# A change to a kernel

A Trainium2 kernel in raw Bass. Each change is traced through the code before it is run; then its result is given, and at the end why.

## The inputs

From the reference program:

~~~python
kernel_name = 'mk_flamingo_gated_d1_seqx_r8_d8fb70'
~~~

The reference program's inputs, by name, type and shape:

~~~text
x: float32 [8, 256, 128]
ctx_1024: float32 [8, 1601, 128]
g_xattn: float32 [1]
g_ffn: float32 [1]
L0_xattn_Wq: float32 [128, 128]
L0_xattn_Wkv: float32 [16, 128]
L0_xattn_Wc: float32 [128, 128]
L0_ffn_router_w: float32 [32, 128]
L0_ffn_router_bias: float32 [32]
L0_ffn_gate_w: float32 [32, 128, 128]
L0_ffn_up_w: float32 [32, 128, 128]
L0_ffn_down_w: float32 [32, 128, 128]
L0_ffn_sgate_w: float32 [512, 128]
L0_ffn_sup_w: float32 [512, 128]
L0_ffn_sdown_w: float32 [128, 512]
~~~

## The kernel

This version passes the check below. Parts that the changes do not touch are left out, as marked.

~~~python
import concourse.bass as bass
from concourse import mybir
from contextlib import ExitStack
F32, BF16, F16, U32 = mybir.dt.float32, mybir.dt.bfloat16, mybir.dt.float16, mybir.dt.uint32
ALU, ACT, AX = mybir.AluOpType, mybir.ActivationFunctionType, mybir.AxisListType
B, L, D, M = 8, 256, 128, 1601
H, DH = 16, 8
LT = L // 128
CHUNK = [401, 400, 400, 400]
CSTART = [0, 401, 801, 1201]
NSTACK = 48
EPS = 1e-5
NT = B * L // 128
E, K, HID = 32, 4, 128
SHC = 4
NDENSE = NT * K
# ... lines 17 to 22 left out
        self.per, self.const = per, const
# ... lines 24 to 31 left out
        self.it, self.c = it, c
    def on(self, stage):
        return 0 <= self.c - stage < B if self.it is None else True
    def b(self, stage):
        return Count(2, self.c - stage)
    def half(self, stage):
        return Count(1, (self.c - stage) // 2)
    def par(self, stage):
        return (self.c - stage) % 2
    def value(self, count):
        if self.it is None:
            return count.const
        return self.it * count.per + count.const
    def wait(self, eng, sem, count):
        if self.it is None and count.const <= 0:
            return
        assert count.const > 0, (sem, count.const)
        eng.wait_ge(sem, self.value(count))
def build(nc, x, ctx_rows, ctx_t, wq_t, wk_rep, wv_t, wc_t, kmask, g_xattn, g_ffn, table, router_t, router_bias,
          gate_up_t, down_t, sgate_t, sup_t, sdown_t, out):
    ctx = ExitStack()
    with ctx:
# ... lines 54 to 65 left out
        ident = sb("ident", [128, 128])
        wq_sb, wkr_sb, wv_sb, wc_sb = sb("wq_sb", [D, D]), sb("wkr_sb", [D, NSTACK]), sb("wv_sb", [D, DH]), sb("wc_sb", [D, D])
# ... lines 68 to 70 left out
        tgx = sb("tgx", [128, 1])
        x_in = sb("x_in", [128, B * LT, D])
        stats = sb("stats", [128, LT, 6])
        mean_var = sb("mean_var", [128, LT, 2])
        var_eps = sb("var_eps", [128, LT])
        rstd = sb("rstd", [128, LT])
        xn = sb("xn", [128, LT, D])
        xn_t = sb("xn_t", [D, L])
        q_t = sb("q_t", [D, 2, L])
# ... lines 80 to 82 left out
        ctx_sb = wide[:, 0:2 * M].rearrange("p (b m) -> p b m", b=2)
        score_sb = wide[:, 2 * M:4 * M].rearrange("p (t m) -> p t m", t=LT)
        top8 = sb("top8", [128, LT, 8])
        top_at = sb("top_at", [128, LT, 8], U32)
        row_base = sb("row_base", [128, 1], U32)
        row_at = sb("row_at", [128, LT, 1], U32)
        mem = sb("mem", [128, LT, D])
        mem_t = sb("mem_t", [D, L])
# ... lines 91 to 99 left out
        row_max = sb("row_max", [128, 2, LT, H])
        neg_max = sb("neg_max", [128, LT, H])
# ... lines 102 to 104 left out
        att_raw = sb("att_raw", [128, 2, 512])
# ... lines 106 to 108 left out
        att_t = sb("att_t", [D, L])
        stats2 = sb("stats2", [128, LT, 6])
        mean_var2 = sb("mean_var2", [128, LT, 2])
        var_eps2 = sb("var_eps2", [128, LT])
        rstd2 = sb("rstd2", [128, LT])
        x2 = sb("x2", [128, LT, D])
        x2_t = sb("x2_t", [D, L])
        x2_all = sb("x2_all", [D, B * L])
        logits = sb("logits", [128, NT, E])
        router_sb, bias_sb = sb("router_sb", [D, E]), sb("bias_sb", [128, E])
# ... lines 119 to 124 left out
        at = 0
# ... lines 126 to 129 left out
        expert_no, tile_limit, token_no, part_no, dense_no, row_no, triangle = views
        tri_bf, ones_bf = sb("tri_bf", [128, 128], BF16), sb("ones_bf", [128, 128], BF16)
        rows_f16 = sb("rows_f16", [128, 128 + NDENSE], F16)
# ... lines 133 to 166 left out
        ffn_loaded, x2_stored = sem("ffn_loaded"), sem("x2_stored")
        dve_ln2, var2_ready, rstd2_ready, x2_ready = sem("dve_ln2"), sem("var2_ready"), sem("rstd2_ready"), sem("x2_ready")
        x2_t_done, x2_t_ready, logit_done, logit_ready = sem("x2_t_done"), sem("x2_t_ready"), sem("logit_done"), sem("logit_ready")
        ring = ps("ring", [128, 4, 512])
        lg = ps("lg", [128, 2, 512])
        pv = ps("pv", [128, 512])
        misc = ps("misc", [128, 512])
        consts_loaded, ident_ready, presets, row_base_set = sem("consts_loaded"), sem("ident_ready"), sem("presets"), sem("row_base_set")
        tanh_ready = sem("tanh_ready")
        waits_passed = sem("waits_passed")
        x_loaded, ctx_loaded = sem("x_loaded"), sem2("ctx_loaded")
        q_written = sem2("q_written")
        q_max_loaded, q_exp_loaded = sem2("q_max_loaded"), sem2("q_exp_loaded")
        shift_loaded = sem("shift_loaded")
        mem_gathered = [sem("mem_gathered0"), sem("mem_gathered1")]
        att_written, att_loaded = sem("att_written"), sem("att_loaded")
        dve_ln, dve_argmax, dve_k, dve_shift, dve_out = sem("dve_ln"), sem("dve_argmax"), sem("dve_k"), sem("dve_shift"), sem("dve_out")
        var_ready, rstd_ready, xn_ready, xn_t_done, xn_t_ready = sem("var_ready"), sem("rstd_ready"), sem("xn_ready"), sem("xn_t_done"), sem("xn_t_ready")
        q_done, q_ready, q_split = sem("q_done"), sem("q_ready"), sem("q_split")
        score_done, score_copied, argmax_read, row_ready = sem("score_done"), sem("score_copied"), sem("argmax_read"), sem("row_ready")
        mem_t_done, mem_t_ready, kv_done, v_ready, k_ready = sem("mem_t_done"), sem("mem_t_ready"), sem("kv_done"), sem("v_ready"), sem("k_ready")
        kv_kept = sem("kv_kept")
        max_done, max_reduced = sem("max_done"), sem("max_reduced")
        neg_ready, shift_t_done, shift_ready = sem("neg_ready"), sem("shift_t_done"), sem("shift_ready")
        exp_mm, exp_done, pv_done, pv_copied = sem("exp_mm"), sem("exp_done"), sem("pv_done"), sem("pv_copied")
        att_ready, out_done, x1_ready = sem("att_ready"), sem("out_done"), sem("x1_ready")
        NL, NA, NK_, NS_, NO = 6, 8, 4, 3, 4
        def passed(eng, st):
            if st.it is not None:
                eng.sem_inc(waits_passed, 1)
        class Chain:
            def __init__(self, eng, st, sm, stage, per):
                self.eng, self.st, self.sm, self.base, self.per, self.n = eng, st, sm, st.b(stage) * per, per, 0
            def link(self, ins, wait=True):
                self.n += 1
                ins.then_inc(self.sm, 1)
                if wait:
                    self.wait()
            def wait(self):
                self.st.wait(self.eng, self.sm, self.base + self.n)
                passed(self.eng, self.st)
            def end(self):
                assert self.n == self.per, self.n
        def dram_batch(ap, st, stage):
            return ap[bass.ds(st.value(st.b(stage)), 1)]
        def load_ctx(sp, st, stage):
            p = st.par(stage)
            st.wait(sp, score_done, st.b(stage) * 8 - 8)
            passed(sp, st)
            sp.dma_start(ctx_sb[:, p], dram_batch(ctx_t, st, stage).rearrange("o d m -> (o d) m")).then_inc(ctx_loaded[p], 16)
        def sp_step(sp, st):
            if st.on(4):
                st.wait(sp, att_written, st.b(4) * 64 + 64)
# ... lines 220 to 223 left out
            if st.on(1):
                p = st.par(1)
                st.wait(sp, q_written[p], st.half(1) * 48 + 48)
                passed(sp, st)
                st.wait(sp, max_done, st.b(1) * 16 - 16)
                passed(sp, st)
                a = dram_batch(q_scr, st, 1).rearrange("o s dd h l -> (o s dd) (h l)")
                sp.dma_start(q_max[0:24, p], a).then_inc(q_max_loaded[p], 16)
                sp.dma_start(q_max[24:40, p], a[0:16]).then_inc(q_max_loaded[p], 16)
                sp.dma_start(q_max[40:48, p], a[0:8]).then_inc(q_max_loaded[p], 16)
            if st.on(0):
                load_ctx(sp, st, 0)
            if st.on(3):
                p = st.par(3)
                st.wait(sp, shift_ready, st.b(3) * 2 + 2)
                passed(sp, st)
                sp.dma_start(q_exp[NSTACK:NSTACK + 1, p], shift_hi[:, :]).then_inc(shift_loaded, 16)
                sp.dma_start(q_exp[NSTACK + 1:NSTACK + 2, p], shift_lo[:, :]).then_inc(shift_loaded, 16)
            if st.on(2):
                p = st.par(2)
                st.wait(sp, q_max_loaded[p], st.half(2) * 48 + 48)
# ... lines 245 to 247 left out
                sp.dma_start(q_exp[0:NSTACK, p], q_max[:, p]).then_inc(q_exp_loaded[p], 16)
            if st.on(0):
# ... lines 250 to 252 left out
                for s in range(3):
                    sp.dma_start(a[:, s].rearrange("o dd h l -> (o h) dd l"), q_parts[:, s]).then_inc(q_written[st.par(0)], 16)
            if st.on(4):
                st.wait(sp, x2_ready, st.b(4) * LT + LT)
                passed(sp, st)
                sp.dma_start(dram_batch(x2_scr.rearrange("(b n) d -> b n d", b=B), st, 4).rearrange("o (t p) d -> p (o t) d", p=128),
                             x2[:, :, :]).then_inc(x2_stored, 16)
            if st.on(3):
                st.wait(sp, pv_copied, st.b(3) * 2 + 2)
                passed(sp, st)
                a = dram_batch(att_scr, st, 3)
                for j in range(4):
                    sp.dma_start(a[:, j].rearrange("o c n -> (o c) n"), att_raw[32 * j:32 * j + 16].rearrange("p r n -> p (r n)")).then_inc(att_written, 16)
        def pool_step(pool, st):
            if st.on(0):
                st.wait(pool, var_ready, st.b(0) + 1)
                nc.gpsimd.tensor_tensor(rstd[:, :], var_eps[:, :], expo[:, :], ALU.pow).then_inc(rstd_ready, 1)
            if st.on(2):
                p = st.par(2)
                st.wait(pool, k_ready, st.b(2) + 1)
                st.wait(pool, v_ready, st.b(2) + 1)
                st.wait(pool, exp_mm, st.b(2) * 16 - 16)
                passed(pool, st)
                nc.gpsimd.tensor_copy(k_exp[0:NSTACK, p], k_max[:, p]).then_inc(kv_kept, 1)
                st.wait(pool, pv_done, st.b(2) * 2 - 2)
                passed(pool, st)
                nc.gpsimd.tensor_copy(v_aug[:, p, :, 0:DH], v_raw[:, p]).then_inc(kv_kept, 1)
            if st.on(1):
                for t in range(LT):
                    st.wait(pool, row_ready, st.b(1) * LT + t + 1)
                    st.wait(pool, mem_t_done, st.b(1))
                    passed(pool, st)
                    nc.gpsimd.indirect_dma_start(
                        out=mem[:, t], out_offset=None, in_=ctx_rows,
                        in_offset=bass.IndirectOffsetOnAxis(ap=row_at[:, t], axis=0)).then_inc(mem_gathered[t], 16)
            if st.on(4):
                st.wait(pool, var2_ready, st.b(4) + 1)
                nc.gpsimd.tensor_tensor(rstd2[:, :], var_eps2[:, :], expo[:, :], ALU.pow).then_inc(rstd2_ready, 1)
            if st.on(0):
                p = st.par(0)
                st.wait(pool, q_ready, st.b(0) + 1)
                if st.it is None:
                    st.wait(pool, q_written[1 - p], Count(0, 48 * ((st.c + 1) // 2)) if p == 1 else Count(0, 48 * (st.c // 2)))
                else:
                    st.wait(pool, q_written[1 - p], (st.half(0) + p) * 48)
                q = q_t[:, p]
                passed(pool, st)
                nc.gpsimd.tensor_copy(q_parts[:, 0], q).then_inc(q_split, 1)
                st.wait(pool, q_split, st.b(0) * 4 + 1)
                nc.gpsimd.tensor_tensor(q_rest[:, 0], q, q_parts[:, 0], ALU.subtract).then_inc(q_split, 1)
                st.wait(pool, q_split, st.b(0) * 4 + 2)
                passed(pool, st)
# ... lines 305 to 342 stand in the diff
        def exp_fill(pe, st, n):
            p = st.par(3)
            c, j = n // 2, n % 2
            st.wait(pe, exp_done, st.b(3) * 16 + n - 1)
            nc.tensor.matmul(lg[:, n % 2], k_exp[:, p, 128 * j:128 * j + 128], q_exp[:, p, 512 * c:512 * c + 512],
                             start=True, stop=True).then_inc(exp_mm, 1)
        def pv_round(pe, st, r):
            p = st.par(3)
            st.wait(pe, kv_kept, st.b(3) * 2 + 2)
            st.wait(pe, exp_done, st.b(3) * 16 + 8 * r + 8)
            st.wait(pe, pv_copied, st.b(3) * 2 + r)
            for j in range(LT):
                for g in range(4):
                    c = 4 * r + g
# ... lines 357 to 460 stand in the diff
            if n % 8 == 0:
# ... lines 462 to 595 stand in the diff
                keys = misc[0:NSTACK, 0:L]
                st.wait(dve, kv_done, st.b(1) + 1)
                st.wait(dve, kv_kept, st.b(1) * 2 - 2)
                nc.vector.tensor_copy(v_raw[:, p], misc[:, L:L + LT * DH].rearrange("p (j v) -> p j v", v=DH)).then_inc(v_ready, 1)
                ch.link(nc.vector.tensor_copy(k_work[:, 0], keys))
                ch.link(nc.vector.scalar_tensor_tensor(k_rest[:, :], k_work[:, 0], kmask_sb[:, 0:1], keys, ALU.mult, ALU.add))
                ch.link(nc.vector.tensor_copy(k_work[:, 1], k_rest[:, :]))
                ch.end()
# ... lines 604 to 609 stand in the diff
            with eng.Fori(0, (B - STAGES + 1) // 2) as it:
                for u in range(2):
                    step(eng, Step(it, STAGES - 1 + u))
            for c in range(B, B + STAGES - 1):
                step(eng, Step(None, c))
        routed = sem("routed")
        exp_ready, mask_ready, rank_done, onehots_ready, slot_done = (
            sem("exp_ready"), sem("mask_ready"), sem("rank_done"), sem("onehots_ready"), sem("slot_done"))
        slot_ready, items_ready, items_loaded, pos_ready = sem("slot_ready"), sem("items_ready"), sem("items_loaded"), sem("pos_ready")
        sh_done, sh_silu, sh_hid, sh_out, sh_copied = sem("sh_done"), sem("sh_silu"), sem("sh_hid"), sem("sh_out"), sem("sh_copied")
        rows_gathered = [sem(f"rows_gathered{i}") for i in range(4)]
        xs_done, xs_copied = sem("xs_done"), sem("xs_copied")
# ... lines 622 to 627 left out
        xs_bank = [pv, misc]
        token_named, pos_named = sem("token_named"), sem("pos_named")
        def bc(ap, axis, shape):
            return ap.unsqueeze(axis).broadcast_to(shape)
        def softmax_and_top(dve):
# ... lines 633 to 638 left out
            ex = onehot.rearrange("p t k e -> p (t k e)")[:, 0:NT * E].rearrange("p (t e) -> p t e", e=E)
            dve.wait_ge(logit_ready, B)
            step(nc.vector.tensor_reduce(top1, logits[:, :], AX.X, ALU.max))
            step(nc.vector.tensor_tensor(logits[:, :], logits[:, :], bc(top1, 2, [128, NT, E]), ALU.subtract))
            dve.wait_ge(exp_ready, 1)
            step(nc.vector.tensor_reduce(total, logits[:, :], AX.X, ALU.add))
            step(nc.vector.reciprocal(inv, total))
            step(nc.vector.tensor_tensor(logits[:, :], logits[:, :], bc(inv, 2, [128, NT, E]), ALU.mult))
            for t in range(NT):
                ins = nc.vector.max(top_p[:, t], logits[:, t])
            step(ins)
            for t in range(NT):
                ins = nc.vector.max_index(top_e[:, t], top_p[:, t], logits[:, t])
            step(ins)
            step(nc.vector.tensor_copy(top_f[:, :], top_e[:, :, 0:K]))
            step(nc.vector.tensor_tensor(onehot, bc(bc(expert_no, 1, [128, NT, E]), 2, [128, NT, K, E]),
                                         bc(top_f[:, :], 3, [128, NT, K, E]), ALU.is_equal))
            step(nc.vector.tensor_reduce(mask[:, :], onehot.rearrange("p t k e -> p t e k"), AX.X, ALU.max))
            dve.sem_inc(mask_ready, 1)
            step(nc.vector.tensor_reduce(four, top_p[:, :, 0:K], AX.X, ALU.add))
# ... lines 659 to 703 left out
            nc.vector.tensor_copy(slot_token[:, :], misc[:, 0:NDENSE]).then_inc(slot_ready, 1)
# ... lines 705 to 707 left out
        def pe_route(pe):
# ... lines 709 to 713 left out
            for t in range(NT):
                last = nc.tensor.matmul(lg[:, 1, 0:E], ones_bf[:, :], mask[:, t], start=(t == 0), stop=(t == NT - 1))
            last.then_inc(rank_done, 1)
            for n in range(NDENSE):
                pe.wait_ge(onehots_ready, n + 1)
                last = nc.tensor.matmul(misc[:, 0:NDENSE], onehot_r[:, n], onehot_g[:, n], start=(n == 0), stop=(n == NDENSE - 1))
            last.then_inc(slot_done, 1)
        def pe_shared(pe, n):
# ... lines 722 to 734 left out
            for t in range(4):
                for c in range(SHC):
                    last = nc.tensor.matmul(pv[:, 128 * t:128 * t + 128], hid_s[:, c, 128 * t:128 * t + 128], sdown_sb[:, c],
# ... lines 738 to 756 left out
        def pe_xs(pe, n, u, first):
# ... lines 758 to 760 left out
            for g in range(4):
                last = nc.tensor.transpose(xs_bank[u][:, 128 * g:128 * g + 128], gathered[:, u, g], ident[:, :])
# ... lines 763 to 783 left out
        def pe_gate_up(pe, q, b, first, experts):
# ... lines 785 to 787 left out
            for w in range(2):
                e = experts[w]
                last = nc.tensor.matmul(ring[:, b, 256 * w:256 * w + 256], x_item[:, b, w], gu_sb[:, bass.ds(e, 1)].rearrange("p o n -> p (o n)"),
                                        start=True, stop=True)
            last.then_inc(gu_done, 1)
        def pe_transpose_hid(pe, q, b, first, experts):
# ... lines 794 to 796 left out
            for w in range(2):
                last = nc.tensor.transpose(ring[:, 2 + b, 128 * w:128 * w + 128], hid[:, b, w], ident[:, :])
            last.then_inc(hid_t_done, 1)
        def pe_down(pe, q, b, first, experts):
# ... lines 801 to 803 left out
            for w in range(2):
                e = experts[w]
                last = nc.tensor.matmul(lg[:, b, 128 * w:128 * w + 128], hid_t[:, b, w], down_sb[:, bass.ds(e, 1)].rearrange("p o n -> p (o n)"),
                                        start=True, stop=True)
            last.then_inc(y_done, 1)
        def dve_item_x(dve, q, b, first, rows):
            if not first:
                dve.wait_ge(gu_done, q - 1)
            for w in range(2):
                last = nc.vector.tensor_copy(x_item[:, b, w], xs_t[:, bass.ds(rows[w], 128)])
# ... lines 814 to 841 left out
        def run_items(eng, parts, engine=None, column=0, top=0, group=None, chase=False):
            back = max(lag for _, lag in parts)
            def turn(j, groups, wait):
                start, peeled = (0, True) if isinstance(j, int) and j == 0 else (2 * back, False)
                values = item_values(engine, j * 8 - start, 8 + start, column, top) if engine else None
                for s in range(4):
                    if wait:
                        eng.wait_ge(xs_copied, j * 2 + (s // 2 + 1))
                    for f, lag in parts:
                        if peeled and s < lag:
                            continue
                        at = start + 2 * (s - lag)
# ... lines 854 to 868 left out
            if back:
                values = item_values(engine, ITEMS - 2 * back, 2 * back, column, top) if engine else None
                for s in range(back):
                    for f, lag in parts:
                        if s < lag:
                            at = 2 * back + 2 * (s - lag)
# ... lines 875 to 887 left out
        def dve_mix(dve, n, u, first):
# ... lines 889 to 897 left out
            nc.vector.scalar_tensor_tensor(result[:, u].unsqueeze(1), mix[:, u].unsqueeze(1), tgf[:, :],
                                           x_in[:, bass.ds(n, 1)], ALU.mult, ALU.add).then_inc(result_ready, 1)
# ... lines 900 to 913 left out
        def _(sp):
# ... lines 915 to 917 left out
            for dst, src in ((gx, g_xattn), (gf, g_ffn), (bias_sb, router_bias)):
                sp.dma_start(dst[:, :], src.rearrange("(o a) -> o a", o=1).broadcast_to([128, dst.shape[1]])).then_inc(consts_loaded, 16)
            for b in range(B):
                sp.dma_start(x_in[:, b * LT:(b + 1) * LT], x[b].rearrange("(t p) d -> p t d", p=128)).then_inc(x_loaded, 16)
# ... lines 922 to 929 left out
            sp.wait_ge(x2_stored, 16 * B + 1)
# ... lines 931 to 933 left out
        def _(pool):
            nc.gpsimd.memset(ident[:, :], 0.0).then_inc(ident_ready, 1)
# ... lines 936 to 943 left out
            nc.gpsimd.memset(xs_t[:, NDENSE * 128:NDENSE * 128 + 128], 0.0).then_inc(pad_zeroed, 1)
            pool.wait_ge(presets, 4)
            run(nc.gpsimd, pool, pool_step)
            pool.wait_ge(x2_stored, 16 * B + 1)
# ... lines 948 to 950 left out
            with pool.Fori(1, NDENSE // 8) as it:
                for u in range(2):
                    pool_rows(pool, it * 2 + u, u, False)
# ... lines 954 to 958 left out
        def _(act):
            act.dma_start(tab[:, :], table).then_inc(ffn_loaded, 16)
            act.dma_start(sgate_sb[:, :], sgate_t.rearrange("d (c h) -> d c h", c=SHC)).then_inc(ffn_loaded, 16)
            act.dma_start(sup_sb[:, :], sup_t.rearrange("d (c h) -> d c h", c=SHC)).then_inc(ffn_loaded, 16)
            act.dma_start(sdown_sb[:, :], sdown_t.rearrange("(c h) d -> h c d", c=SHC)).then_inc(ffn_loaded, 16)
            act.dma_start(gu_sb[:, :], gate_up_t).then_inc(ffn_loaded, 16)
            act.dma_start(down_sb[:, :], down_t).then_inc(ffn_loaded, 16)
            act.wait_ge(consts_loaded, 144)
            nc.scalar.activation(tgx[:, :], gx[:, :], ACT.Tanh).then_inc(tanh_ready, 1)
# ... lines 968 to 970 left out
            nc.scalar.activation(logits[:, :], logits[:, :], ACT.Exp).then_inc(exp_ready, 1)
            act_shared(act, 0)
            with act.Fori(1, NT // 4) as it:
                act_shared(act, it)
            run_items(act, [(act_silu, 0), (act_hid_t, 1), (act_y, 2)], group=act_xs)
        @block.tensor
        def _(pe):
# ... lines 978 to 980 left out
            run(nc.tensor, pe, pe_step)
            pe_route(pe)
            pe.wait_ge(ffn_loaded, 96)
            pe_shared(pe, 0)
            with pe.Fori(1, NT // 4) as it:
                pe_shared(pe, it)
            pe.wait_ge(sh_copied, NT // 4)
            pe.wait_ge(items_loaded, 32)
            run_items(pe, [(pe_gate_up, 0), (pe_transpose_hid, 1), (pe_down, 2)], mybir.EngineType.PE, 0, E - 1, group=pe_xs)
        @block.vector
        def _(dve):
# ... lines 992 to 1006 stand in the diff
                dve_shared(dve, it)
            dve.wait_ge(pad_zeroed, 1)
            dve.wait_ge(items_loaded, 32)
            run_items(dve, [(dve_hid, 2), (dve_item_x, 0)], mybir.EngineType.DVE, 1, NDENSE * 128, chase=True)
            dve.wait_ge(sh_copied, NT // 4)
            quads(dve, dve_mix)
def kernel(**inp):
    import numpy as np
    import concourse.bacc as bacc
    from concourse.bass_utils import run_bass_kernel_spmd
    f = {k: np.ascontiguousarray(v) for k, v in inp.items()}
# ... lines 1018 to 1026 left out
    table = np.concatenate([row(E), row(NT, 128), row(NT, 128) + part, part, row(NDENSE), row(128),
                            np.triu(np.ones((128, 128), np.float32), 1)], 1)
    gate, up, down = (f["L0_ffn_" + n] for n in ("gate_w", "up_w", "down_w"))
    arrays = {
        "x": f["x"], "ctx_rows": ctx_in.reshape(B * M, D), "ctx_t": ctx_in.transpose(0, 2, 1), "wq_t": f["L0_xattn_Wq"].T,
# ... lines 1032 to 1044 left out
~~~

## The check

Each version is built for the chip and then run in the instruction-level simulator with its race detector on. The run must end, and the outputs must be finite and agree with the reference within bounds. A version can fail by a data race, a semaphore race, a deadlock, NaN or inf, wrong values, a read of memory that it has not written, or a refusal by the build. The simulator fills memory that was never written with NaN and refuses most reads of bytes that still belong to an earlier tile.

## Change 1, to the kernel above

~~~diff
--- before.py
+++ after.py
@@ -305,38 +305,17 @@
                 nc.gpsimd.tensor_copy(q_parts[:, 1], q_rest[:, 0]).then_inc(q_split, 1)
                 st.wait(pool, q_split, st.b(0) * 4 + 3)
                 nc.gpsimd.tensor_tensor(q_parts[:, 2], q_rest[:, 0], q_parts[:, 1], ALU.subtract).then_inc(q_split, 1)
-        def score_tile(pe, st, t):
-            p = st.par(1)
-            for c, (at, n) in enumerate(zip(CSTART, CHUNK)):
-                if t == 0:
-                    st.wait(pe, max_reduced, st.b(3) * 16 + 12 + c + 1) if st.it is not None or st.c >= 3 else None
-                    if st.it is None and st.c < 3:
-                        st.wait(pe, score_copied, st.b(1) * 8 - 3 + c)
-                elif st.on(2):
-                    st.wait(pe, max_reduced, st.b(2) * 16 + c + 1)
-                else:
-                    st.wait(pe, score_copied, st.b(1) * 8 + c + 1)
-                nc.tensor.matmul(ring[:, c, 0:n], q_t[:, p, 128 * t:128 * t + 128], ctx_sb[:, p, at:at + n],
-                                 start=True, stop=True).then_inc(score_done, 1)
+        def score_fill(pe, st, i):
+            p, t, c = st.par(1), i // 4, i % 4
+            st.wait(pe, score_copied, st.b(1) * 8 + i - 1)
+            nc.tensor.matmul(ring[:, i % 2, 0:CHUNK[c]], q_t[:, p, 128 * t:128 * t + 128], ctx_sb[:, p, CSTART[c]:CSTART[c] + CHUNK[c]],
+                             start=True, stop=True).then_inc(score_done, 1)
         def max_fill(pe, st, n):
-            p = st.par(2)
-            k = n % 4
-            t, hp = n // 8, n % 8
-            if n < 4:
-                if st.on(1):
-                    st.wait(pe, score_copied, st.b(1) * 8 + k + 1)
-                else:
-                    st.wait(pe, max_reduced, st.b(2) * 16 - 4 + k + 1)
-            elif n < 8:
-                if st.on(1):
-                    st.wait(pe, score_copied, st.b(1) * 8 + 4 + k + 1)
-                else:
-                    st.wait(pe, max_reduced, st.b(2) * 16 + n - 4 + 1)
-            else:
-                st.wait(pe, max_reduced, st.b(2) * 16 + n - 4 + 1)
+            p, t, hp = st.par(2), n // 8, n % 8
+            st.wait(pe, max_reduced, st.b(2) * 16 + n - 1)
             for w in range(2):
                 h = 2 * hp + w
-                last = nc.tensor.matmul(ring[:, k, 256 * w:256 * w + 256],
+                last = nc.tensor.matmul(ring[:, 2 + n % 2, 256 * w:256 * w + 256],
                                         q_max[:, p, h * L + 128 * t:h * L + 128 * t + 128], k_max[:, p],
                                         start=True, stop=True)
             last.then_inc(max_done, 1)
@@ -357,104 +336,132 @@
                     last = nc.tensor.matmul(pv[32 * g:32 * g + 32], v_aug[:, p, j], probs[:, j, 512 * c:512 * c + 512],
                                             start=(j == 0), stop=(j == LT - 1))
             last.then_inc(pv_done, 1)
-        def pe_step(pe, st):
+        def pe_scores(pe, st, span):
             if st.on(1):
-                p = st.par(1)
-                st.wait(pe, q_ready, st.b(1) + 1)
-                st.wait(pe, ctx_loaded[p], st.half(1) * 16 + 16)
-                score_tile(pe, st, 0)
+                if span[0] == 0:
+                    st.wait(pe, q_ready, st.b(1) + 1)
+                    st.wait(pe, ctx_loaded[st.par(1)], st.half(1) * 16 + 16)
+                for i in range(*span):
+                    score_fill(pe, st, i)
+        def pe_max(pe, st, span):
+            if st.on(2):
+                if span[0] == 0:
+                    st.wait(pe, k_ready, st.b(2) + 1)
+                    st.wait(pe, q_max_loaded[st.par(2)], st.half(2) * 48 + 48)
+                for n in range(*span):
+                    max_fill(pe, st, n)
+        def pe_exp(pe, st, span):
+            if st.on(3):
+                if span[0] == 0:
+                    st.wait(pe, shift_loaded, st.b(3) * 32 + 32)
+                    st.wait(pe, q_exp_loaded[st.par(3)], st.half(3) * 16 + 16)
+                    st.wait(pe, kv_kept, st.b(3) * 2 + 1)
+                for n in range(*span):
+                    exp_fill(pe, st, n)
+        def misc_free(pe, st, use):
+            readers = [(3, shift_ready, 2), (0, xn_t_ready, 1), (0, q_ready, 1), (4, x1_ready, LT), (1, mem_t_ready, 1),
+                       (1, k_ready, 1), (4, x2_t_ready, 2), (4, logit_ready, 1)]
+            for n in range(use - 1, -1, -1):
+                stage, sm, per = readers[n]
+                if st.on(stage):
+                    st.wait(pe, sm, st.b(stage) * per + per)
+                    return
+        def pe_shift(pe, st):
             if st.on(3):
                 st.wait(pe, neg_ready, st.b(3) + 1)
+                misc_free(pe, st, 0)
                 for t in range(LT):
                     last = nc.tensor.transpose(misc[0:H, 128 * t:128 * t + 128], neg_max[:, t], ident[:, :])
                 last.then_inc(shift_t_done, 1)
+        def pe_xn(pe, st):
             if st.on(0):
                 st.wait(pe, xn_ready, st.b(0) * LT + LT)
-                st.wait(pe, shift_ready, st.b(3) * 2 + 2) if st.on(3) else None
+                misc_free(pe, st, 1)
                 for t in range(LT):
                     last = nc.tensor.transpose(misc[:, 128 * t:128 * t + 128], xn[:, t], ident[:, :])
                 last.then_inc(xn_t_done, 1)
-            if st.on(2):
-                p = st.par(2)
-                st.wait(pe, k_ready, st.b(2) + 1)
-                st.wait(pe, q_max_loaded[p], st.half(2) * 48 + 48)
-                for n in range(4):
-                    max_fill(pe, st, n)
+        def pe_q(pe, st):
+            if st.on(0):
+                misc_free(pe, st, 2)
+                nc.tensor.matmul(misc[:, 0:L], wq_sb[:, :], xn_t[:, :], start=True, stop=True).then_inc(q_done, 1)
+        def pe_out(pe, st):
+            if st.on(4):
+                st.wait(pe, att_ready, st.b(4) + 1)
+                misc_free(pe, st, 3)
+                for t in range(LT):
+                    last = nc.tensor.matmul(misc[:, 128 * t:128 * t + 128], att_t[:, 128 * t:128 * t + 128], wc_sb[:, :],
+                                            start=True, stop=True)
+                last.then_inc(out_done, 1)
+        def pe_mem(pe, st):
             if st.on(1):
-                score_tile(pe, st, 1)
-            if st.on(0):
-                st.wait(pe, xn_t_ready, st.b(0) + 1)
-                nc.tensor.matmul(misc[:, 0:L], wq_sb[:, :], xn_t[:, :], start=True, stop=True).then_inc(q_done, 1)
-            if st.on(3):
-                p = st.par(3)
-                st.wait(pe, shift_loaded, st.b(3) * 32 + 32)
-                st.wait(pe, q_exp_loaded[p], st.half(3) * 16 + 16)
-                st.wait(pe, kv_kept, st.b(3) * 2 + 1)
-            for n in range(12):
-                if st.on(3):
-                    exp_fill(pe, st, n)
-                if st.on(2):
-                    max_fill(pe, st, 4 + n)
-                if n == 3 and st.on(4):
-                    st.wait(pe, att_ready, st.b(4) + 1)
-                    if st.on(0):
-                        st.wait(pe, q_ready, st.b(0) + 1)
-                    elif st.on(3):
-                        st.wait(pe, shift_ready, st.b(3) * 2 + 2)
-                    for t in range(LT):
-                        last = nc.tensor.matmul(misc[:, 128 * t:128 * t + 128], att_t[:, 128 * t:128 * t + 128], wc_sb[:, :],
-                                                start=True, stop=True)
-                    last.then_inc(out_done, 1)
-                if n == 9 and st.on(3):
-                    pv_round(pe, st, 0)
-            if st.on(4):
-                st.wait(pe, x2_ready, st.b(4) * LT + LT)
-                for t in range(LT):
-                    last = nc.tensor.transpose(misc[:, 128 * t:128 * t + 128], x2[:, t], ident[:, :])
-                last.then_inc(x2_t_done, 1)
-            if st.on(1):
-                if st.on(4):
-                    st.wait(pe, x2_t_ready, st.b(4) * 2 + 2)
-                elif st.on(0):
-                    st.wait(pe, q_ready, st.b(0) + 1)
-                elif st.on(3):
-                    st.wait(pe, shift_ready, st.b(3) * 2 + 2)
+                misc_free(pe, st, 4)
                 for t in range(LT):
                     st.wait(pe, mem_gathered[t], st.b(1) * 16 + 16)
                     last = nc.tensor.transpose(misc[:, 128 * t:128 * t + 128], mem[:, t], ident[:, :])
                 last.then_inc(mem_t_done, 1)
-            if st.on(3):
-                for n in range(12, 16):
-                    exp_fill(pe, st, n)
-            if st.on(4):
-                st.wait(pe, x2_t_ready, st.b(4) * 2 + 2)
-                if st.on(1):
-                    st.wait(pe, mem_t_ready, st.b(1) + 1)
-                for t in range(LT):
-                    last = nc.tensor.matmul(misc[:, E * t:E * t + E], x2_t[:, 128 * t:128 * t + 128], router_sb[:, :],
-                                            start=True, stop=True)
-                last.then_inc(logit_done, 1)
-                st.wait(pe, logit_ready, st.b(4) + 1)
+        def pe_kv(pe, st):
             if st.on(1):
-                st.wait(pe, mem_t_ready, st.b(1) + 1)
+                misc_free(pe, st, 5)
                 nc.tensor.matmul(misc[0:NSTACK, 0:L], wkr_sb[:, :], mem_t[:, :], start=True, stop=True)
                 for j in range(LT):
                     last = nc.tensor.matmul(misc[:, L + DH * j:L + DH * j + DH], mem_t[:, 128 * j:128 * j + 128], wv_sb[:, :],
                                             start=True, stop=True)
                 last.then_inc(kv_done, 1)
+        def pe_x2(pe, st):
+            if st.on(4):
+                st.wait(pe, x2_ready, st.b(4) * LT + LT)
+                misc_free(pe, st, 6)
+                for t in range(LT):
+                    last = nc.tensor.transpose(misc[:, 128 * t:128 * t + 128], x2[:, t], ident[:, :])
+                last.then_inc(x2_t_done, 1)
+        def pe_logits(pe, st):
+            if st.on(4):
+                misc_free(pe, st, 7)
+                for t in range(LT):
+                    last = nc.tensor.matmul(misc[:, E * t:E * t + E], x2_t[:, 128 * t:128 * t + 128], router_sb[:, :],
+                                            start=True, stop=True)
+                last.then_inc(logit_done, 1)
+        def pe_step(pe, st):
+            pe_scores(pe, st, (0, 4))
+            pe_shift(pe, st)
+            pe_scores(pe, st, (4, 6))
+            pe_xn(pe, st)
+            pe_max(pe, st, (0, 2))
+            pe_scores(pe, st, (6, 8))
+            pe_max(pe, st, (2, 4))
+            pe_q(pe, st)
+            pe_exp(pe, st, (0, 4))
+            pe_max(pe, st, (4, 6))
+            pe_exp(pe, st, (4, 6))
+            pe_max(pe, st, (6, 8))
+            pe_exp(pe, st, (6, 8))
+            pe_max(pe, st, (8, 10))
+            pe_out(pe, st)
+            pe_exp(pe, st, (8, 10))
+            if st.on(3):
+                pv_round(pe, st, 0)
+            pe_mem(pe, st)
+            pe_max(pe, st, (10, 12))
+            pe_exp(pe, st, (10, 12))
+            pe_kv(pe, st)
+            pe_max(pe, st, (12, 14))
+            pe_exp(pe, st, (12, 14))
+            pe_x2(pe, st)
+            pe_max(pe, st, (14, 15))
+            pe_exp(pe, st, (14, 16))
+            pe_logits(pe, st)
+            pe_max(pe, st, (15, 16))
+            misc_free(pe, st, 8)
             if st.on(3):
                 pv_round(pe, st, 1)
+        def copy_scores(act, st, span):
             if st.on(1):
-                st.wait(pe, k_ready, st.b(1) + 1)
-                st.wait(pe, v_ready, st.b(1) + 1)
-        def copy_scores(act, st, t):
-            if t == 0:
-                st.wait(act, argmax_read, st.b(1) * LT - 1)
-            else:
-                st.wait(act, argmax_read, st.b(1) * LT)
-            for c, (at, n) in enumerate(zip(CSTART, CHUNK)):
-                st.wait(act, score_done, st.b(1) * 8 + 4 * t + c + 1)
-                nc.scalar.copy(score_sb[:, t, at:at + n], ring[:, c, 0:n]).then_inc(score_copied, 1)
+                for i in range(*span):
+                    t, c = i // 4, i % 4
+                    if c == 0:
+                        st.wait(act, argmax_read, st.b(1) * LT + t - 1)
+                    st.wait(act, score_done, st.b(1) * 8 + i + 1)
+                    nc.scalar.copy(score_sb[:, t, CSTART[c]:CSTART[c] + CHUNK[c]], ring[:, i % 2, 0:CHUNK[c]]).then_inc(score_copied, 1)
         def exp_tile(act, st, n):
             c, j = n // 2, n % 2
             st.wait(act, exp_mm, st.b(3) * 16 + n + 1)
@@ -462,134 +469,127 @@
                 st.wait(act, pv_done, st.b(3) * 2 + n // 8 - 1)
             nc.scalar.activation(probs[:, j, 512 * c:512 * c + 512], lg[:, n % 2], ACT.Exp,
                                  scale=DH ** -0.5).then_inc(exp_done, 1)
+        def act_exp(act, st, span):
+            if st.on(3):
+                for n in range(*span):
+                    exp_tile(act, st, n)
+        def act_att(act, st, r):
+            if st.on(3):
+                st.wait(act, pv_done, st.b(3) * 2 + r + 1)
+                if r == 0:
+                    st.wait(act, att_written, st.b(3) * 64)
+                nc.scalar.copy(att_raw[:, r], pv[:, :]).then_inc(pv_copied, 1)
         def act_step(act, st):
-            if st.on(1):
-                copy_scores(act, st, 0)
+            copy_scores(act, st, (0, 6))
             if st.on(0):
                 st.wait(act, xn_t_done, st.b(0) + 1)
                 st.wait(act, q_done, st.b(0))
                 nc.scalar.copy(xn_t[:, :], misc[:, 0:L]).then_inc(xn_t_ready, 1)
-            if st.on(1):
-                copy_scores(act, st, 1)
+            copy_scores(act, st, (6, 8))
             if st.on(0):
                 p = st.par(0)
                 st.wait(act, q_done, st.b(0) + 1)
                 st.wait(act, score_done, st.b(0) * 8 - 8)
                 st.wait(act, q_split, st.b(0) * 4 - 4)
                 nc.scalar.copy(q_t[:, p], misc[:, 0:L]).then_inc(q_ready, 1)
-            if st.on(3):
-                for n in range(12):
-                    exp_tile(act, st, n)
-                st.wait(act, pv_done, st.b(3) * 2 + 1)
-                st.wait(act, att_written, st.b(3) * 64)
-                nc.scalar.copy(att_raw[:, 0], pv[:, :]).then_inc(pv_copied, 1)
+            act_exp(act, st, (0, 10))
+            act_att(act, st, 0)
+            if st.on(1):
+                st.wait(act, mem_t_done, st.b(1) + 1)
+                st.wait(act, kv_done, st.b(1))
+                nc.scalar.copy(mem_t[:, :], misc[:, 0:L]).then_inc(mem_t_ready, 1)
+            act_exp(act, st, (10, 14))
             if st.on(4):
                 st.wait(act, x2_t_done, st.b(4) + 1)
                 nc.scalar.copy(x2_t[:, :], misc[:, 0:L]).then_inc(x2_t_ready, 1)
                 nc.scalar.copy(x2_all[:, bass.ds(st.value(st.b(4) * L), L)], misc[:, 0:L]).then_inc(x2_t_ready, 1)
+            act_exp(act, st, (14, 16))
+            act_att(act, st, 1)
+        def dve_argmax_value(dve, st, t):
             if st.on(1):
-                st.wait(act, mem_t_done, st.b(1) + 1)
-                st.wait(act, kv_done, st.b(1))
-                nc.scalar.copy(mem_t[:, :], misc[:, 0:L]).then_inc(mem_t_ready, 1)
+                st.wait(dve, score_copied, st.b(1) * 8 + 4 * t + 4)
+                passed(dve, st)
+                nc.vector.max(top8[:, t], score_sb[:, t]).then_inc(dve_argmax, 1)
+        def dve_argmax_index(dve, st, t):
+            if st.on(1):
+                st.wait(dve, dve_argmax, st.b(1) * LT + t + 1)
+                passed(dve, st)
+                nc.vector.max_index(top_at[:, t], top8[:, t], score_sb[:, t]).then_inc(argmax_read, 1)
+                st.wait(dve, argmax_read, st.b(1) * LT + t + 1)
+                st.wait(dve, mem_gathered[t], st.b(1) * 16)
+                passed(dve, st)
+                nc.vector.tensor_tensor(row_at[:, t], top_at[:, t, 0:1], row_base[:, :], ALU.add).then_inc(row_ready, 1)
+                if t == LT - 1:
+                    st.wait(dve, row_ready, st.b(1) * LT + LT)
+                    nc.vector.tensor_scalar(row_base[:, :], row_base[:, :], float(M), None, ALU.add).then_inc(row_base_set, 1)
+                    st.wait(dve, row_base_set, st.b(1) + 2)
+        def reduce_max(dve, st, span):
+            if st.on(2):
+                p = st.par(2)
+                for n in range(*span):
+                    t, hp = n // 8, n % 8
+                    st.wait(dve, max_done, st.b(2) * 16 + n + 1)
+                    nc.vector.tensor_reduce(row_max[:, p, t, 2 * hp:2 * hp + 2],
+                                            ring[:, 2 + n % 2].rearrange("p (w m) -> p w m", w=2),
+                                            AX.X, ALU.max).then_inc(max_reduced, 1)
+        def dve_neg(dve, st):
             if st.on(3):
-                for n in range(12, 16):
-                    exp_tile(act, st, n)
-            if st.on(3):
-                st.wait(act, pv_done, st.b(3) * 2 + 2)
-                nc.scalar.copy(att_raw[:, 1], pv[:, :]).then_inc(pv_copied, 1)
-        def argmax_tile(dve, st, t, ch):
-            st.wait(dve, score_copied, st.b(1) * 8 + 4 * t + 4)
-            passed(dve, st)
-            ch.link(nc.vector.max(top8[:, t], score_sb[:, t]))
-            nc.vector.max_index(top_at[:, t], top8[:, t], score_sb[:, t]).then_inc(argmax_read, 1)
-            st.wait(dve, argmax_read, st.b(1) * LT + t + 1)
-            st.wait(dve, mem_gathered[t], st.b(1) * 16)
-            passed(dve, st)
-            nc.vector.tensor_tensor(row_at[:, t], top_at[:, t, 0:1], row_base[:, :], ALU.add).then_inc(row_ready, 1)
-        def reduce_max(dve, st, n):
-            p = st.par(2)
-            t, hp = n // 8, n % 8
-            st.wait(dve, max_done, st.b(2) * 16 + n + 1)
-            nc.vector.tensor_reduce(row_max[:, p, t, 2 * hp:2 * hp + 2], ring[:, n % 4].rearrange("p (w m) -> p w m", w=2),
-                                    AX.X, ALU.max).then_inc(max_reduced, 1)
-        def dve_step(dve, st):
-            if st.on(3):
-                p = st.par(3)
                 st.wait(dve, max_reduced, st.b(3) * 16 + 16)
                 st.wait(dve, shift_t_done, st.b(3))
-                nc.vector.tensor_scalar(neg_max[:, :], row_max[:, p], -1.0, None, ALU.mult).then_inc(neg_ready, 1)
-            if st.on(0):
-                p = st.par(0)
-                ch = Chain(dve, st, dve_ln, 0, 2 * LT)
-                xb = x_in[:, bass.ds(st.value(st.b(0) * LT), LT)]
-                for t in range(LT):
-                    ch.link(nc.vector.bn_stats(stats[:, t], xb[:, t]), wait=False)
-                ch.wait()
-                for t in range(LT):
-                    ch.link(nc.vector.bn_aggr(mean_var[:, t], stats[:, t]), wait=False)
-                ch.wait()
-                ch.end()
-                nc.vector.tensor_scalar(var_eps[:, :], mean_var[:, :, 1], EPS, None, ALU.add).then_inc(var_ready, 1)
-                st.wait(dve, rstd_ready, st.b(0) + 1)
-                st.wait(dve, xn_t_done, st.b(0))
-                for t in range(LT):
-                    nc.vector.tensor_scalar(xn[:, t], xb[:, t], mean_var[:, t, 0:1], rstd[:, t:t + 1],
-                                            ALU.subtract, ALU.mult).then_inc(xn_ready, 1)
+                nc.vector.tensor_scalar(neg_max[:, :], row_max[:, st.par(3)], -1.0, None, ALU.mult).then_inc(neg_ready, 1)
+        def dve_shift_parts(dve, st):
             if st.on(3):
                 st.wait(dve, shift_t_done, st.b(3) + 1)
                 st.wait(dve, shift_loaded, st.b(3) * 32)
                 nc.vector.tensor_copy(shift_hi[:, :], misc[0:H, 0:L]).then_inc(shift_ready, 1)
                 st.wait(dve, shift_ready, st.b(3) * 2 + 1)
                 nc.vector.tensor_tensor(shift_lo[:, :], misc[0:H, 0:L], shift_hi[:, :], ALU.subtract).then_inc(shift_ready, 1)
-            if st.on(1):
-                argmax_ch = Chain(dve, st, dve_argmax, 1, LT)
-                argmax_tile(dve, st, 0, argmax_ch)
-            if st.on(2):
-                for n in range(4):
-                    reduce_max(dve, st, n)
+        def layer_stats(dve, st, stage, xb, stats_, mean_var_, var_, link_sem, var_sem):
+            ch = Chain(dve, st, link_sem, stage, 2 * LT)
+            passed(dve, st)
+            for t in range(LT):
+                ch.link(nc.vector.bn_stats(stats_[:, t], xb[:, t]), wait=False)
+            ch.wait()
+            for t in range(LT):
+                ch.link(nc.vector.bn_aggr(mean_var_[:, t], stats_[:, t]), wait=False)
+            ch.wait()
+            ch.end()
+            nc.vector.tensor_scalar(var_[:, :], mean_var_[:, :, 1], EPS, None, ALU.add).then_inc(var_sem, 1)
+        def batch_rows(st, stage):
+            return x_in[:, bass.ds(st.value(st.b(stage) * LT), LT)]
+        def dve_xn(dve, st):
+            if st.on(0):
+                xb = batch_rows(st, 0)
+                st.wait(dve, rstd_ready, st.b(0) + 1)
+                st.wait(dve, xn_t_done, st.b(0))
+                for t in range(LT):
+                    nc.vector.tensor_scalar(xn[:, t], xb[:, t], mean_var[:, t, 0:1], rstd[:, t:t + 1],
+                                            ALU.subtract, ALU.mult).then_inc(xn_ready, 1)
+        def dve_att(dve, st):
             if st.on(4):
                 st.wait(dve, att_loaded, st.b(4) * 32 + 32)
                 ch = Chain(dve, st, dve_out, 4, 1)
                 ch.link(nc.vector.reciprocal(att_inv[:, :], att_den[:, :]))
                 ch.end()
                 nc.vector.tensor_tensor(att_t[:, :], att_num[:, :], att_inv[:, :], ALU.mult).then_inc(att_ready, 1)
-            if st.on(1):
-                argmax_tile(dve, st, 1, argmax_ch)
-                argmax_ch.end()
-                st.wait(dve, row_ready, st.b(1) * LT + LT)
-                nc.vector.tensor_scalar(row_base[:, :], row_base[:, :], float(M), None, ALU.add).then_inc(row_base_set, 1)
-                st.wait(dve, row_base_set, st.b(1) + 2)
-            for n in range(4, 16):
-                if st.on(2):
-                    reduce_max(dve, st, n)
-                if n == 8 and st.on(4):
-                    st.wait(dve, out_done, st.b(4) + 1)
-                    xb = x_in[:, bass.ds(st.value(st.b(4) * LT), LT)]
-                    for t in range(LT):
-                        nc.vector.scalar_tensor_tensor(xb[:, t], misc[:, 128 * t:128 * t + 128], tgx[:, :], xb[:, t],
-                                                       ALU.mult, ALU.add).then_inc(x1_ready, 1)
-                    st.wait(dve, x1_ready, st.b(4) * LT + LT)
-                    ch = Chain(dve, st, dve_ln2, 4, 2 * LT)
-                    passed(dve, st)
-                    for t in range(LT):
-                        ch.link(nc.vector.bn_stats(stats2[:, t], xb[:, t]), wait=False)
-                    ch.wait()
-                    for t in range(LT):
-                        ch.link(nc.vector.bn_aggr(mean_var2[:, t], stats2[:, t]), wait=False)
-                    ch.wait()
-                    ch.end()
-                    nc.vector.tensor_scalar(var_eps2[:, :], mean_var2[:, :, 1], EPS, None, ALU.add).then_inc(var2_ready, 1)
-                if n == 11 and st.on(4):
-                    st.wait(dve, rstd2_ready, st.b(4) + 1)
-                    st.wait(dve, x2_stored, st.b(4) * 16 + 1)
-                    for t in range(LT):
-                        nc.vector.tensor_scalar(x2[:, t], xb[:, t], mean_var2[:, t, 0:1], rstd2[:, t:t + 1],
-                                                ALU.subtract, ALU.mult).then_inc(x2_ready, 1)
+        def dve_x1(dve, st):
             if st.on(4):
-                st.wait(dve, logit_done, st.b(4) + 1)
-                nc.vector.tensor_tensor(logits[:, bass.ds(st.value(st.b(4) * LT), LT)],
-                                        misc[:, 0:LT * E].rearrange("p (t e) -> p t e", e=E),
-                                        bias_sb[:, :].unsqueeze(1).broadcast_to([128, LT, E]), ALU.add).then_inc(logit_ready, 1)
+                xb = batch_rows(st, 4)
+                st.wait(dve, out_done, st.b(4) + 1)
+                for t in range(LT):
+                    nc.vector.scalar_tensor_tensor(xb[:, t], misc[:, 128 * t:128 * t + 128], tgx[:, :], xb[:, t],
+                                                   ALU.mult, ALU.add).then_inc(x1_ready, 1)
+                st.wait(dve, x1_ready, st.b(4) * LT + LT)
+                layer_stats(dve, st, 4, xb, stats2, mean_var2, var_eps2, dve_ln2, var2_ready)
+        def dve_x2(dve, st):
+            if st.on(4):
+                xb = batch_rows(st, 4)
+                st.wait(dve, rstd2_ready, st.b(4) + 1)
+                st.wait(dve, x2_stored, st.b(4) * 16 + 1)
+                for t in range(LT):
+                    nc.vector.tensor_scalar(x2[:, t], xb[:, t], mean_var2[:, t, 0:1], rstd2[:, t:t + 1],
+                                            ALU.subtract, ALU.mult).then_inc(x2_ready, 1)
+        def dve_keys(dve, st):
             if st.on(1):
                 p = st.par(1)
                 ch = Chain(dve, st, dve_k, 1, 3)
@@ -604,6 +604,36 @@
                 st.wait(dve, max_done, st.b(1) * 16 - 16)
                 nc.vector.scalar_tensor_tensor(k_max[:, p], k_work[:, 1], kmask_sb[:, 1:2], k_rest[:, :],
                                                ALU.mult, ALU.add).then_inc(k_ready, 1)
+        def dve_logits(dve, st):
+            if st.on(4):
+                st.wait(dve, logit_done, st.b(4) + 1)
+                nc.vector.tensor_tensor(logits[:, bass.ds(st.value(st.b(4) * LT), LT)],
+                                        misc[:, 0:LT * E].rearrange("p (t e) -> p t e", e=E),
+                                        bias_sb[:, :].unsqueeze(1).broadcast_to([128, LT, E]), ALU.add).then_inc(logit_ready, 1)
+        def dve_step(dve, st):
+            dve_neg(dve, st)
+            if st.on(0):
+                layer_stats(dve, st, 0, batch_rows(st, 0), stats, mean_var, var_eps, dve_ln, var_ready)
+            dve_shift_parts(dve, st)
+            dve_xn(dve, st)
+            dve_argmax_value(dve, st, 0)
+            reduce_max(dve, st, (0, 2))
+            dve_argmax_index(dve, st, 0)
+            reduce_max(dve, st, (2, 4))
+            dve_argmax_value(dve, st, 1)
+            reduce_max(dve, st, (4, 6))
+            dve_argmax_index(dve, st, 1)
+            reduce_max(dve, st, (6, 8))
+            dve_att(dve, st)
+            reduce_max(dve, st, (8, 10))
+            dve_x1(dve, st)
+            reduce_max(dve, st, (10, 12))
+            dve_keys(dve, st)
+            reduce_max(dve, st, (12, 13))
+            dve_x2(dve, st)
+            reduce_max(dve, st, (13, 15))
+            dve_logits(dve, st)
+            reduce_max(dve, st, (15, 16))
         def run(nc_engine, eng, step):
             for c in range(STAGES - 1):
                 step(eng, Step(None, c))
@@ -992,15 +1022,15 @@
             nc.vector.memset(row_base[:, :], 0).then_inc(row_base_set, 1)
             nc.vector.memset(x2[:, :], 0.0).then_inc(x2_stored, 1)
             nc.vector.memset(ones_bf[:, :], 1.0)
-            dve.wait_ge(ffn_loaded, 96)
-            nc.vector.tensor_copy(tri_bf[:, :], triangle)
-            nc.vector.tensor_copy(rows_f16[:, 0:128], row_no)
-            nc.vector.tensor_copy(rows_f16[:, 128:128 + NDENSE], dense_no)
             dve.wait_ge(row_base_set, 1)
             dve.wait_ge(consts_loaded, 144)
             dve.wait_ge(tanh_ready, 2)
             dve.wait_ge(x_loaded, B * 16)
             run(nc.vector, dve, dve_step)
+            dve.wait_ge(ffn_loaded, 96)
+            nc.vector.tensor_copy(tri_bf[:, :], triangle)
+            nc.vector.tensor_copy(rows_f16[:, 0:128], row_no)
+            nc.vector.tensor_copy(rows_f16[:, 128:128 + NDENSE], dense_no)
             softmax_and_top(dve)
             dve_shared(dve, 0)
             with dve.Fori(1, NT // 4) as it:
~~~

### Trace

1. Hunks in order.
- `score_tile` becomes `score_fill`: scores use ring banks 0 and 1 only, waiting on `score_copied`.
- `max_fill` uses ring banks 2 and 3, waiting on `max_reduced`.
- `pe_step` is cut into span helpers, with `misc_free` guarding PSUM bank `misc`. The final `k_ready`/`v_ready` waits and the inline `logit_ready` wait go.
- `copy_scores`, `act_exp`, `act_att`, `act_step`: new ACT order, ring bank `i % 2`.
- DVE helpers: argmax split in value and index, `reduce_max` on bank `2 + n % 2`, `layer_stats` shared, new order in `dve_step`.
- The `ffn_loaded` wait and the copies to `tri_bf` and `rows_f16` move behind `run`.

2. Score banks. Fill i waits `st.b(1) * 8 + i - 1`, so copies up to i-2 are done.
- Batch 0: i=0 gives -1 and i=1 gives 0, both skipped on fresh banks; i=2 waits 1 (copy 0, bank 0); i=7 waits 6 (copy 5, bank 1).
- Batch 3, i=0: waits 23, so copy 22 counted from 0 (fill 6 of batch 2, bank 0) is done.
- Batch 7, i=7: waits 62, and copy 61 is bank 1.

ACT reads `ring[:, i % 2, 0:CHUNK[c]]` after `score_done` 8b+i+1. Writer and reader name the same bank, and widths 401 or 400 fit 512 fp32.

3. Max banks. Fill n waits `16b + n - 1`; DVE reads `ring[:, 2 + n % 2]` after `max_done` 16b+n+1. For n=0 of batch 1 the wait is 15, so reduction 14 (n=14, bank 2) is done. n=15 waits 16b+14, whose last reduction is n=13, bank 3. No bank is shared with the scores, so dropping the old cross waits between the two families leaves nothing open.

4. Does `misc_free` cover every reuse of `misc`? PE program order is shift, xn, q, out, mem, kv, x2, logits, matching uses 0 to 7. Use k scans from `readers[k-1]` down to the latest active one.
- Middle step, all on: xn waits `shift_ready` 2b+2, q waits `xn_t_ready`, out waits `q_ready`, mem waits `x1_ready` 2b+2, kv waits `mem_t_ready`, x2 waits `k_ready`, logits waits `x2_t_ready` 2b+2, and use 8 waits `logit_ready`.
- c=1 (stages 1, 0): mem falls back to `q_ready`; use 8 finds `k_ready`.
- c=8 (stage 0 off): out falls back to `shift_ready`.
- c=11 (stage 4 only): out finds none, but step 10 ended with `misc_free(..., 8)` on `logit_ready`.

Use 0 has no wait, and the same end-of-step call guards it.

5. `k_ready` replaces `k_ready` plus `v_ready`. Is the `v_raw` read of `misc` finished by then? It is the first DVE instruction of `dve_keys`; three links each wait on `dve_k`, and the k_max instruction carries `k_ready`. The Trainium skill's PSUM page calls the VectorE queue strict FIFO, and the increments behind those three waits come from later instructions of that queue. The keys operand is also read before `k_ready`. The pool still waits `v_ready` itself. Covered.

6. Operand data on PE. `pe_q` reads `xn_t`: use 2 resolves to `xn_t_ready`, since stage 0 is on whenever the helper runs. `pe_kv` reads `mem_t` through `mem_t_ready`, `pe_logits` reads `x2_t` through `x2_t_ready`. Each data wait survived as the misc wait.

7. Deadlock, first third of a full step. PE: s0-3, shift, s4-5, xn, m0-1, s6-7, m2-3, q. ACT: copies 0-5, xn_t, copies 6-7, q_t. DVE: neg, stats, shift parts, xn, value 0, r0-1, index 0, r2-3.
- s5 needs copy 3, with no xn dependence.
- xn needs `shift_ready` (DVE, after PE shift) and `xn_ready`, whose rstd comes from the pool after `var_ready`, issued before the shift parts.
- s7 waits copied 6 (copy 5), ahead of xn_t in ACT order.
- Copy 4 waits `argmax_read` 2b, from the previous step.
- m3 waits two reductions, r0-1, which follow value 0 on `score_copied` 8b+4.

No cycle.

8. Middle third. PE: e0-3, m4-5, e4-5, m6-7, e6-7, m8-9, out, e8-9, pv0, mem, m10-11, e10-11, kv. DVE: value 1, r4-5, index 1, r6-7, att, r8-9, x1, r10-11, keys. ACT: exp 0-9, att 0, mem_t.
- r4-5 come after value 1, which needs copy 7, already ahead of q_t on ACT.
- x1 needs `out_done`; out needs `att_ready`, issued before r8.
- mem needs `x1_ready` and the gathers; the pool gathers after `row_ready` from index 1, ahead of x1.
- att 0 waits pv0, which needs exp_done 8 and e9 filled.
- e11 waits exp_done 10, i.e. exp 9, before att 0.
- keys need `kv_done`; kv needs mem_t, and m10-11 precede kv. The `kv_kept` 2b-2 wait is met by the pool's stage 2 block.

It drains.

9. Last third. PE: m12-13, e12-13, x2, m14, e14-15, logits, m15, free 8, pv1. DVE: r12, x2, r13-14, logits, r15. ACT: exp 10-13, x2_t, exp 14-15, att 1.
- m13 waits r11, before keys.
- x2 on DVE needs rstd2, from the pool after its gathers.
- m14 waits 13 reductions: r12, before DVE x2.
- e15 waits exp 13, before x2_t.
- DVE logits follow r14; m14 is issued before PE logits.
- m15 waits 14, met by r13. pv1 needs exp 15 and `pv_copied` from att 0.

Closed as well.

10. SBUF reuse under the new order.
- `score_sb[:, t]`: the copy waits 2b+t-1, which is the batch b-1 index for that t.
- `row_max` alternates by parity, and `neg_max` waits `shift_t_done` b(3).
- `x2_t`: ACT rewrites after `x2_t_done`, issued behind the previous logits matmuls on PE, whose matmuls complete in program order.
- `mem_t` waits `kv_done` b(1).
- `top8` to index: wait on `dve_argmax` 2b+t+1; index to `row_at`: wait on `argmax_read`.
- `row_base` waits `row_ready` before its rewrite.
- `att_t`: the previous readers end before `out_done`, waited by the previous x1.
- `k_max[:, p]` keeps `max_done` 16b-16 and `kv_kept`.

11. Counts in the loop: `wait` asserts a positive constant. Whatever stage it touches, the printed b(4) starts at 0 if STAGES (unprinted) is 5, and every new b(4) count adds per or 1. b(3) starts at 1, so `exp_done` 16-1, `att_written` 64 and `shift_t_done` 1 hold. Each `layer_stats` chain makes 4 links, equal to `2 * LT`.

12. Moved copies. `tri_bf` and `rows_f16` are now written after `run`. The printed `pe_route` is fed by `mask_ready`, which DVE increments after many later steps; lines 709 to 713 and the `rows_f16` reader are left out. `expert_no`, another member of `views`, is read after `run` too, so the table survives. DVE's own later reads sit behind stepped instructions. The six loads come from ACT without depending on DVE.

13. Weighing: no cycle, open bank or stale count was found. The riskiest new access is PE's x2 transpose into `misc` over DVE's v and key reads, closed by `(1, k_ready, 1)` in `readers`. What remains is unseen code around the routing waits. The forecast is a pass.

Verdict before the run: it passes the check (chance of passing: 90 in 100).

### Result

The version passed the check.

## Why change 1 passed

A near version deadlocked:

~~~text
DeadlockException: Deadlock detected!
simulate(): machine quiescent with 7 timeline(s) still parked — deadlock:
  Core 0: DVE waits for PE, PE waits for DVE.
  The program has branches, so an instruction said to be still to come may never run.
  Core 0: DVE is stuck at I-4194 (TensorReduce, kernel.py:532): max_done (Sem153) is 42 and must be >= 43. PE I-2209 (Matmult, kernel.py:318) adds 1 on each pass of its loop, and PE is stuck in that loop at I-2339; 63 more instructions would add to it.
[cut]
~~~

From that version to this one:

~~~diff
--- before.py
+++ after.py
@@ -626,7 +626,7 @@
             reduce_max(dve, st, (6, 8))
             dve_att(dve, st)
-            reduce_max(dve, st, (8, 11))
+            reduce_max(dve, st, (8, 10))
             dve_x1(dve, st)
-            reduce_max(dve, st, (11, 12))
+            reduce_max(dve, st, (10, 12))
             dve_keys(dve, st)
             reduce_max(dve, st, (12, 13))
~~~

One place where a single span end decides the result is the interleaving of the DVE reductions with `dve_x1`. PE issues `pe_max(pe, st, (8, 10))`, `pe_out`, `pe_exp(pe, st, (8, 10))`, `pv_round(pe, st, 0)`, `pe_mem`, and only then `pe_max(pe, st, (10, 12))`. With stage 4 on, `misc_free(pe, st, 4)` makes `pe_mem` wait for `x1_ready`, which only `dve_x1` increments. DVE may therefore reduce no further than n=9 before `dve_x1`, and `reduce_max(dve, st, (8, 10))` stops exactly there.

The near version used `(8, 11)`. Its message has `max_done` at 42 with 43 needed. The wait `st.b(2) * 16 + n + 1` gives 43 for batch 2, n=10, and 42 means that fills 0 to 9 are done. DVE waits for fill 10. PE cannot reach that fill, likely parked in `pe_mem` on `x1_ready`, since the message does not name PE's semaphore. `dve_x1` stands behind the stuck reduction, so the cycle closes.

The rule comes from the code: in each engine's program order, a reduction placed before `dve_x1` must have its fill placed before `pe_mem`. The message confirms that DVE waits for fill 10 and that DVE and PE wait for each other. In the passing version fill 10 itself waits for `max_reduced` 41, which r0 to r8 meet, and `reduce_max(dve, st, (10, 12))` comes after `dve_x1`.

On a chip. No chip run of this version is shown, and a pass in the simulator leaves that open.

The trace in hindsight. The forecast was right. Step 8 decided it: it set out the orders "r8-9, x1, r10-11" and "pv0, mem, m10-11", and noted that mem needs `x1_ready`. It did not say that one more reduction before x1 would close a cycle. Step 11 rests on an unprinted STAGES of 5. Step 12 rests on left-out lines for the `rows_f16` reader and for PE's wait on `mask_ready`. The pass settles both doubts for the simulator only. Step 13 named the x2 transpose into `misc` as the riskiest access, while the near run shows that one more reduction before `dve_x1` deadlocks.

To carry over. When work on two engines is re-interleaved in spans, check at each cross-engine wait that every item the consumer places before its own signal is issued by the producer before it waits for that signal, and test the span ends one item either way.
